# A change to a kernel

A Trainium2 kernel in Tile. Each change is traced through the code before it is run; then its result is given, and at the end why.

## The inputs

The reference program's inputs, by name, type and shape:

~~~text
x: float32 [8, 56, 56, 192]
L0_conv_p_w: float32 [576, 192]
L0_conv_p_b: float32 [576]
L0_conv_q_w: float32 [576, 192]
L0_conv_q_b: float32 [576]
L0_conv_v_w: float32 [576, 192]
L0_conv_v_b: float32 [576]
L0_conv_o_w: float32 [192, 576]
L0_conv_o_b: float32 [192]
L0_conv_slope: float32 [1, 576]
L0_conv_t1_w0: float32 [32, 1]
L0_conv_t1_b0: float32 [32]
L0_conv_t1_ws: float32 [3, 32, 32]
L0_conv_t1_bs: float32 [3, 32]
L0_conv_t1_wo: float32 [576, 32]
L0_conv_t1_bo: float32 [576]
L0_conv_t2_w0: float32 [32, 1]
L0_conv_t2_b0: float32 [32]
L0_conv_t2_ws: float32 [3, 32, 32]
L0_conv_t2_bs: float32 [3, 32]
L0_conv_t2_wo: float32 [576, 32]
L0_conv_t2_bo: float32 [576]
L1_conv_p_w: float32 [576, 192]
L1_conv_p_b: float32 [576]
L1_conv_q_w: float32 [576, 192]
L1_conv_q_b: float32 [576]
L1_conv_v_w: float32 [576, 192]
L1_conv_v_b: float32 [576]
L1_conv_o_w: float32 [192, 576]
L1_conv_o_b: float32 [192]
L1_conv_slope: float32 [1, 576]
L1_conv_t1_w0: float32 [32, 1]
L1_conv_t1_b0: float32 [32]
L1_conv_t1_ws: float32 [3, 32, 32]
L1_conv_t1_bs: float32 [3, 32]
L1_conv_t1_wo: float32 [576, 32]
L1_conv_t1_bo: float32 [576]
L1_conv_t2_w0: float32 [32, 1]
L1_conv_t2_b0: float32 [32]
L1_conv_t2_ws: float32 [3, 32, 32]
L1_conv_t2_bs: float32 [3, 32]
L1_conv_t2_wo: float32 [576, 32]
L1_conv_t2_bo: float32 [576]
L2_conv_dw_kernel: float32 [7, 7, 1, 192]
L2_conv_dw_bias: float32 [192]
L2_conv_ln_gamma: float32 [192]
L2_conv_ln_beta: float32 [192]
L2_conv_w0: float32 [192, 768]
L2_conv_b0: float32 [768]
L2_conv_w1: float32 [768, 192]
L2_conv_b1: float32 [192]
L2_conv_gamma: float32 [192]
L3_conv_Wq: float32 [192, 192]
L3_conv_Wk: float32 [192, 192]
L3_conv_Wv: float32 [192, 192]
L3_conv_Wfc: float32 [192, 192]
L3_conv_bfc: float32 [192]
L3_conv_pos_embedding: float32 [13, 13]
~~~

## The kernel

This version passes the check below. Parts that the changes do not touch are left out, as marked.

~~~python
import math
from contextlib import ExitStack
import numpy as np
import concourse.bacc as bacc
import concourse.bass as bass
import concourse.tile as tile
from concourse import mybir
from concourse.bass_utils import run_bass_kernel_spmd
from concourse.masks import make_identity
F32 = mybir.dt.float32
AF = mybir.ActivationFunctionType
ALU = mybir.AluOpType
AX = mybir.AxisListType
PSUM = bass.MemoryType.PSUM
DRAM = bass.MemoryType.DRAM
ENGINES = {mybir.EngineType.PE, mybir.EngineType.Activation, mybir.EngineType.DVE}
B, H, W, C = 8, 56, 56, 192
T = H * W
HALF = [slice(0, 64), slice(64, 128)]
TT = 448
NT = T // TT
D1 = 576
DC = 64
GN_EPS = 1e-5
def view(ap, offset, dims):
    return bass.AP(ap.tensor, ap.offset + offset, [ap.ap[0], *dims])
class Net:
    def __init__(self, ctx, tc, dram, inputs):
        self.tc, self.nc, self.dram, self.inp = tc, tc.nc, dram, inputs
        nc = self.nc
        self.const = ctx.enter_context(tc.tile_pool(name="const", bufs=1))
        self.ident = self.const.tile([128, 128], F32, name="ident")
        make_identity(nc, self.ident)
        self.pmat = self.const.tile([128, 6, 128], F32, name="pmat")
        nc.sync.dma_start(self.pmat, inputs["pmat"])
        self.gneps = self.const.tile([128, 1], F32, name="gneps")
        nc.gpsimd.memset(self.gneps, GN_EPS)
        ps = ctx.enter_context(tc.tile_pool(name="ps", bufs=4, space=PSUM))
        self.bank2 = lambda: ps.tile([128, 2, 512], F32, name="bank2")
        self.norms = []
    def pair_gn_tile(self, name):
        return self.const.tile([128, B // 2, 3, 2], F32, name=name)
    def pair_gn_finish(self, st, gn, j):
        nc, pool = self.nc, self.const
        mv = pool.tile([128, 3, 2], F32, name="gn_mv", bufs=2)
# ... lines 46 to 60 left out
        mean = pool.tile([128, 3], F32, name="gn_mean", bufs=2)
        nc.vector.tensor_copy(mean, grouped(mv[:, :, 0]))
        dev = pool.tile([128, 3], F32, name="gn_dev", bufs=2)
# ... lines 64 to 67 left out
        std = pool.tile([128, 3], F32, name="gn_std", bufs=2)
        nc.scalar.activation(std, grouped(dev), AF.Sqrt, bias=self.gneps)
        nc.vector.reciprocal(gn[:, j, :, 0], std)
        nc.vector.scalar_tensor_tensor(
            gn[:, j, :, 1], mean, -1.0, gn[:, j, :, 0], ALU.mult, ALU.mult
        )
    def norm_part(self):
        while self.norms:
            try:
                next(self.norms[0])
                return
            except StopIteration:
                self.norms.pop(0)
    def all_norms(self):
        while self.norms:
            self.norm_part()
            if self.norms:
                yield -1.0
    def load_pair(self, to, xs, j, tok):
        self.nc.sync.dma_start(to, xs[j, :, :, tok].rearrange("k p t -> p k t"))
    def store_pair(self, xs, j, tok, of):
        self.nc.gpsimd.dma_start(xs[j, :, :, tok].rearrange("k p t -> p k t"), of)
    def store_samples(self, xs, j, tok, of):
        for s in range(2):
            self.nc.gpsimd.dma_start(xs[j + 4 * s, 0:128, tok], of[:, s, :])
            self.nc.gpsimd.dma_start(xs[j + 4 * s, 128:C, tok], of[HALF[s], 2, :])
    def decay_tables(self, L, p, tables):
        nc, inp = self.nc, self.inp
        tv = p.tile([32, 111], F32, name="tv", bufs=1)
        nc.sync.dma_start(tv, inp["tvec"])
        pows = []
        for c in range(5):
            m = min(128, D1 - 128 * c)
            sl = p.tile([128, 1], F32, name="sl")
# ... lines 102 to 104 left out
            pw = p.tile([128, 64], F32, name="pw", bufs=5)
            nc.gpsimd.memset(pw[:m, 0:1], 1.0)
            n = 1
            while n < 64:
# ... lines 109 to 112 left out
                if n < 64:
                    sq = p.tile([128, 1], F32, name="sl")
# ... lines 115 to 117 left out
        for d in range(2):
            t = f"{L}_t{d + 1}"
            w0 = p.tile([32, 2], F32, name="w0")
            nc.sync.dma_start(w0[:, 0:1], inp[f"{t}_w0"])
            nc.sync.dma_start(w0[:, 1:2], inp[f"{t}_b0"])
            ws = p.tile([32, 3, 32], F32, name="ws")
            nc.sync.dma_start(ws, inp[f"{t}_ws"])
            bs = p.tile([32, 3], F32, name="bs")
            nc.sync.dma_start(bs, inp[f"{t}_bs"])
            wo = p.tile([32, D1], F32, name="wo")
            nc.sync.dma_start(wo, inp[f"{t}_wo"])
            bo = p.tile([128, 5], F32, name="bo")
            nc.sync.dma_start(bo, inp[f"{t}_bo"])
            h = p.tile([32, 111], F32, name="h")
            nc.vector.tensor_scalar(h, tv, w0[:, 0:1], w0[:, 1:2], ALU.mult, ALU.add)
            nc.vector.tensor_scalar(h, h, 0.0, None, ALU.max)
            for i in range(3):
                hp = self.bank2()[:32, 0, :111]
                nc.tensor.matmul(hp, ws[:, i, :], h, start=True, stop=True)
                h = p.tile([32, 111], F32, name="h")
                nc.vector.tensor_scalar(h, hp, bs[:, i : i + 1], 0.0, ALU.add, ALU.max)
            for c in range(5):
                m = min(128, D1 - 128 * c)
                ap = self.bank2()[:, 0, :111]
                nc.tensor.matmul(
                    ap[:m], wo[:, 128 * c : 128 * c + m], h, start=True, stop=True
                )
                a = p.tile([128, 112], F32, name="a")
# ... lines 146 to 157 left out
    def input_stats(self, xs, gn, j0, p):
        nc = self.nc
        for j in (j0, j0 + 1):
            st = self.tp.tile([128, 3, 14, 6], F32, name="st", bufs=2)
            for t in range(NT):
                x = p.tile([128, 3, TT], F32, name="x", bufs=7)
                self.load_pair(x, xs, j, slice(t * TT, (t + 1) * TT))
                for k in range(3):
                    nc.vector.bn_stats(st[:, k, t, :], x[:, k, :])
            self.norms.append(self.pair_gn_finish(st[:, :, :NT], gn, j))
            for more in self.all_norms():
                pass
    def tno_qv(self, L, j0, xs, gn, qv):
        nc, p, inp = self.nc, self.tp, self.inp
        GT = 256
        if j0 == 0:
            self.wq = self.wqp.tile([128, 3, 2 * D1], F32, name="wq", bufs=1)
# ... lines 175 to 177 left out
        def load(g):
            t0, n = g * GT, min(GT, T - g * GT)
            x = p.tile([128, 2, 3, GT], F32, name="t6")
            of = xs[j0 : j0 + 2, :, :, t0 : t0 + n].rearrange("j k p t -> p (j k) t")
            nc.sync.dma_start(x[:, :, :, :n].rearrange("p j k t -> p (j k) t"), of)
            return x, t0, n
        def normalize(x, t0, n):
            for j in range(2):
                for k in range(3):
                    nc.scalar.activation(
                        x[:, j, k, :n],
                        x[:, j, k, :n],
                        AF.Identity,
                        bias=gn[:, j0 + j, k, 1:2],
                        scale=gn[:, j0 + j, k, 0:1],
                    )
        def unit(x, s, m, c0, n, z):
# ... lines 195 to 213 left out
        def multiply(m, n, z, at, c0):
# ... lines 215 to 218 left out
            prod = p.tile([128, 4, DC * 4], F32, name="t4")
# ... lines 220 to 222 left out
            stores[:] = [
                lambda: nc.sync.dma_start(
                    qv[2 * n0 : 2 * n0 + 2 * k, at : at + m, :].rearrange("n t e -> t n e"),
                    prod[:m, :k].rearrange("p n (h e) -> p (n h) e", h=2),
# ... lines 227 to 233 left out
        yield from self.all_norms()
        normalize(*loaded[0])
        late = None
        for g in range(groups):
            x, t0, n = loaded.pop(0)
            for s in range(0, n, 128):
                m = min(128, n - s)
                for c0 in range(0, 2 * D1, 512):
                    k = min(512, 2 * D1 - c0)
                    if late is not None:
                        multiply(*late)
                    if c0 == 1024 and s + 128 >= n and g + 1 < groups:
                        normalize(*loaded[0])
                    z = p.tile([128, 512, 4], F32, name="t8")
                    unit(x, s, m, c0, k, z)
# ... lines 249 to 252 left out
        multiply(*late)
        stores[0]()
    def tno_toeplitz(self, j0, tables, qv, o):
        nc, p = self.nc, self.tz
        PR = H // 2
        def load(n):
            blk, d = divmod(n, 2)
            q = p.tile([128, H, 128], F32, name="q", bufs=2)
            if d == 0:
                for half, eng in ((0, nc.sync), (1, nc.scalar)):
                    of = qv[2 * blk + half, :T].rearrange("(h w) e -> w h e", w=W)
                    eng.dma_start(q[64 * half : 64 * half + W], of)
            else:
                of = qv[2 * blk : 2 * blk + 2].rearrange("n (h w) e -> (n h) (w e)", w=W)
                nc.scalar.dma_start(q.rearrange("p i e -> p (i e)"), of)
            return q
        def matrices(n):
            blk, d = divmod(n, 2)
            tab = tables[d]
            for half in range(2):
                at = tab.offset + (blk * DC + 32 * half) * 112
                src = bass.AP(tab.tensor, at, [[1, H], [112, 32], [1, H]])
                to = self.tms[n % 2][64 * half : 64 * half + H, : 32 * H]
                nc.scalar.dma_start(to.rearrange("p (c w) -> p c w", w=H), src)
        def along(n, q, ot, g):
            tm = self.tms[n % 2]
            pt = self.bank2()
            for j in range(4):
                c = 4 * g + j
                for s in range(2):
                    for r in range(2):
                        rows = slice(64 * r, 64 * r + 56)
                        nc.tensor.matmul(
                            pt[64 * s : 64 * s + 64, r, j * 112 : (j + 1) * 112],
                            tm[rows, c * H : c * H + 64],
                            q[rows, PR * s : PR * s + PR, 4 * c : 4 * c + 4],
                            start=True,
                            stop=True,
                        )
            nc.scalar.copy(
                view(ot, 4 * g, [[112 * 32, 2], [32, 112], [1, 4]]),
                view(pt, 0, [[512, 2], [1, 112], [112, 4]]),
            )
        def turned(d, ot, s, r, i0, n):
            pz = self.bank2().rearrange("p k (i q) -> p (k i) q", q=128)
            for i in range(n):
                at = (r * PR + i0 + i) * 128
                nc.tensor.transpose(pz[:, i, :120], ot[:120, at : at + 128], self.ident[:120, :120])
            if d == 0:
                to = view(s, r * T + i0 * W + 55, [[W, n], [PR * W, 2], [-1, W]])
                nc.vector.tensor_copy(to, view(pz, 0, [[128, n], [64, 2], [1, 56]]))
            else:
                to = view(s, r * T + 55 * W + i0, [[-W, H], [PR, 2], [1, n]])
                nc.vector.tensor_add(to, to, view(pz, 0, [[1, 56], [64, 2], [128, n]]))
        def store(blk, s, half):
            for b in range(4):
                part, row = divmod(blk * DC + 32 * half, 128)
                if part < 4:
                    part += b // 2 * 4
                else:
                    part, row = 8, row + b // 2 * 64
                to = o[j0 + b % 2, part, row : row + 32, :]
                nc.gpsimd.dma_start(to, s[32 * b : 32 * b + 32, half, :])
        NS = 2 * (D1 // DC)
        loaded = []
        for n in range(2):
            loaded.append(load(n))
            matrices(n)
        yield 8.0
        late = []
        for n in range(NS):
            blk, d = divmod(n, 2)
            q = loaded.pop(0)
            ot = p.tile([128, 2 * PR * 128], F32, name="ot", bufs=1)
            if d == 0:
                s = p.tile([128, 2, T], F32, name="s", bufs=1)
            for g in range(8):
                along(n, q, ot, g)
                if g % 4 == 3:
                    if g == 7 and n + 2 < NS:
                        loaded.append(load(n + 2))
                        matrices(n + 2)
                    yield 3.2
                    for f in late:
                        store(*f)
                    late = []
            for u in range(8):
                turned(d, ot, s, u // 4, u % 4 * 7, 7)
                if u % 4 == 3:
                    yield 3.2
                    for f in late:
                        store(*f)
                    late = [(blk, s, u // 4)] if d == 1 else []
        for f in late:
            store(*f)
    def tno_out(self, L, j0, xs, gn, o, ys, gn_next):
        nc, p, inp = self.nc, self.tp, self.inp
        N = 224
        if j0 == 0:
            self.wo = p.tile([128, 2 * D1 + 5 * C + 7], F32, name="wo", bufs=1)
        wo = self.wo
        pw = wo[:, : 2 * D1].rearrange("p (k c) -> p k c", k=2)
        ow = wo[:, 2 * D1 : 2 * D1 + 5 * C].rearrange("p (k c) -> p k c", k=5)
        pb, ob = wo[:, 2 * D1 + 5 * C : -2], wo[:, -2:]
        for to, name in ((pw, "pw"), (ow, "ow"), (pb, "pb"), (ob, "ob")) if j0 == 0 else ():
            nc.sync.dma_start(to, inp[f"{L}_{name}"])
        def load_x(j, t):
            x = p.tile([128, 3, 2 * N], F32, name="t6")
            self.load_pair(x, xs, j, slice(t * N, (t + 2) * N))
            return x
        def load_s(j, t):
            s = p.tile([128, 9, N], F32, name="t8")
            nc.sync.dma_start(s, o[j, :, :, t * N : (t + 1) * N].rearrange("k p t -> p k t"))
            return s
        def normalize(j, x):
            xn = p.tile([128, 3, N], F32, name="t4")
            for k in range(3):
                nc.vector.tensor_scalar(
                    xn[:, k, :], x[:, k, :], gn[:, j, k, 0:1], gn[:, j, k, 1:2], ALU.mult, ALU.add
                )
            return xn
        def step(now, before, after):
            if now:
                xn, s = now[5], now[3]
                gs = [self.bank2() for i in range(2)]
            if before:
                g = before[3]
            P = self.bank2()
            po2, rem = P[:, 0, 256 : 256 + N], P[:, 1, 256 : 256 + N]
            mm = nc.tensor.matmul
            if now:
                for c in range(4):
                    for b in range(2):
                        mm(
                            gs[c // 2][:, b, c % 2 * 256 : c % 2 * 256 + N],
                            pw[:, 0, 128 * c : 128 * c + 128],
                            xn[:, b],
                            start=c % 2 == 0,
                            stop=False,
                        )
            if before:
                for c in range(4):
                    for b in range(2):
                        mm(P[:, b, :N], ow[:, c, 0:128], g[:, 4 * b + c], start=c == 0, stop=False)
            if now:
                for c in range(4):
                    for b in range(2):
                        mm(
                            gs[c // 2][:, b, c % 2 * 256 : c % 2 * 256 + N],
                            pw[HALF[b], 1, 128 * c : 128 * c + 128],
                            xn[HALF[b], 2],
                            start=False,
                            stop=c % 2 == 1,
                        )
            if before:
                for b in range(2):
                    mm(P[:, b, :N], ow[HALF[b], 4, 0:128], g[HALF[b], 8], start=False, stop=b == 1 and not now)
            if now:
                for b in range(2):
                    mm(rem[HALF[b]], pw[:, 0, 512:D1], xn[:, b], start=not before, stop=False)
            if before:
                for c in range(4):
                    for b in range(2):
                        mm(po2[HALF[b]], ow[:, c, 128:C], g[:, 4 * b + c], start=False, stop=False)
            for b in range(2):
                if now:
                    mm(rem[HALF[b]], pw[HALF[b], 1, 512:D1], xn[HALF[b], 2], start=False, stop=True)
                if before:
                    e = 1 - b
                    mm(po2[HALF[e]], ow[HALF[e], 4, 128:C], g[HALF[e], 8], start=False, stop=True)
            if now:
                for i in range(2):
                    pg = p.tile([128, 2, 2, N], F32, name="t4")
                    for c in range(2):
                        nc.scalar.activation(
                            pg[:, c],
                            view(gs[i], c * 256, [[512, 2], [1, N]]),
                            AF.Silu,
                            bias=pb[:, 2 * i + c : 2 * i + c + 1],
                        )
                    gates.append(pg)
            if before:
                j, t, x, g, st, _ = before
                y = g[:, 0:3]
                nc.vector.scalar_tensor_tensor(
                    y[:, 0:2], P[:, :, :N], ob[:, 0:1], x[:, 0:2], ALU.add, ALU.add
                )
                nc.vector.scalar_tensor_tensor(y[:, 2], po2, ob[:, 1:2], x[:, 2], ALU.add, ALU.add)
                self.store_pair(ys, j, slice(t * N, (t + 1) * N), y)
            if now:
                pg = p.tile([128, N], F32, name="t1", bufs=1)
                nc.scalar.activation(pg, rem, AF.Silu, bias=pb[:, 4:5])
                gates.append(pg)
            return normalize(*after) if after else None
        gates = []
        def gate(s):
            for i in range(2):
                to = view(s, 2 * i * N, [[N, 2], [4 * N, 2], [1, N]])
                nc.vector.tensor_mul(to, to, gates[i])
            nc.vector.tensor_mul(s[:, 8], s[:, 8], gates[2])
            gates.clear()
        def numbers(j, t, y, st):
            for k in range(3):
                nc.vector.bn_stats(st[:, k, t, :], y[:, k, :])
            if t == T // N - 1:
                self.norms.append(self.pair_gn_finish(st, gn_next, j))
        tiles = [(j, t) for j in (j0, j0 + 1) for t in range(T // N)]
        before = None
        x2 = load_x(*tiles[0])
        s = load_s(*tiles[0])
        yield 0.0
        xn = normalize(j0, x2[:, :, :N])
        done = None
        for n, (j, t) in enumerate(tiles):
            self.norm_part()
            if before:
                gate(before[3])
            if done:
                numbers(*done)
            if t == 0:
                st = p.tile([128, 3, T // N, 6], F32, name="st", bufs=2)
            x = x2[:, :, t % 2 * N : t % 2 * N + N]
            now = (j, t, x, s, st, xn)
            after = None
            if n + 1 < len(tiles):
                if t % 2 == 0 and n + 2 < len(tiles):
                    x2_next = load_x(*tiles[n + 2])
                s = load_s(*tiles[n + 1])
                if t % 2:
                    x2 = x2_next
                at = (t + 1) % 2 * N
                after = tiles[n + 1][0], x2[:, :, at : at + N]
            xn = step(now, before, after)
            if before:
                done = *before[:2], before[3][:, 0:3], before[4]
            before = now
            yield 10.7
        gate(before[3])
        numbers(*done)
        step(None, before, None)
        numbers(*before[:2], before[3][:, 0:3], before[4])
    @staticmethod
    def weave(lane, steps=None, after=None, given=0.0, lo=0.04, hi=0.92, begin=0.9):
        total, done, gave = sum(t for _, t in lane), 0.0, 0.0
        following = [gen for gen, _ in lane[1:]] + [after]
        for (gen, t), then in zip(lane, following):
            end = done + begin * t
            for dt in gen:
                if dt is None:
                    continue
                if dt < 0:
                    gave += next(steps, 0.0) if steps is not None else 0.0
                done += max(dt, 0.0)
                if done > end and then is not None:
                    if then is after:
                        for more in steps or ():
                            pass
                    if next(then) is not None:
                        then = None
                want = (done / total - lo) / (hi - lo) * given
                while steps is not None and gave < want:
                    more = next(steps, None)
                    if more is None:
                        break
                    gave += max(more, 0.0)
        for more in steps or ():
            pass
    @staticmethod
    def part(gen, t):
        for dt in gen:
            yield dt
            t -= dt
            if t <= 0:
                return
    def tno_layers(self, x0, x1, x2, gn, last):
        tc, nc = self.tc, self.nc
        LS = ("L0", "L1")
        tables = [
            [self.dram.tile([D1, 112], F32, name=f"{L}_tab{d}") for d in range(2)] for L in LS
        ]
        qvs = {
            j0: self.dram.tile([D1 // 32, 64 * W, 128], F32, name=f"qv{j0}") for j0 in (0, 2)
        }
        o = [self.dram.tile([B // 2, 9, 128, T], F32, name=f"{L}_sum") for L in LS]
        x = (x0, x1, x2)
        with ExitStack() as ctx, ExitStack() as wqp:
            self.wqp = wqp.enter_context(tc.tile_pool(name="wqp", bufs=1, side="right"))
            self.tp = ctx.enter_context(tc.tile_pool(name="tp", bufs=3))
            Q = lambda i, j0: self.tno_qv(LS[i], j0, x[i], gn[i], qvs[j0])
            O = lambda i, j0: self.tno_out(LS[i], j0, x[i], gn[i], o[i], x[i + 1], gn[i + 1])
            TZ = lambda i, j0: self.tno_toeplitz(j0, tables[i], qvs[j0], o[i])
            QT, OT, TZT = 25 * 2.25 * 5.3, 28 * 10.7, 8 + 72 * 3.2
            with tc.tile_pool(name="tab", bufs=2) as tab:
                self.input_stats(x0, gn[0], 0, tab)
                self.decay_tables("L0", tab, tables[0])
                first = Q(0, 0)
                for n in range(20):
                    next(first)
                self.input_stats(x0, gn[0], 2, tab)
                none = tab.tile([112, 512], F32, name="none", bufs=1)
                nc.gpsimd.memset(none, 0.0)
                for qv in qvs.values():
                    to = qv[:, T:].rearrange("n (p k) e -> p n (k e)", p=112)
                    nc.gpsimd.dma_start(to, view(none, 0, [[0, D1 // 32], [1, 512]]))
                self.decay_tables("L1", tab, tables[1])
                lanes = [[(first, QT)], [(Q(0, 2), QT)], [(O(0, 0), OT), (Q(1, 0), QT)]]
                lanes += [[(O(0, 2), OT), (Q(1, 2), QT)], [(O(1, 0), OT)], [(O(1, 2), OT)]]
                self.weave(lanes[0], after=lanes[1][0][0])
            in_order = tc.manual_schedule(engines=ENGINES)
            with tc.tile_pool(name="tz", bufs=1) as self.tz, in_order:
                self.tms = []
                for i in range(2):
                    tm = self.tz.tile([120, 32 * H + 8], F32, name=f"tm{i}")
                    nc.gpsimd.memset(tm, 0.0)
                    self.tms.append(tm)
                for n, tz in enumerate((TZ(0, 0), TZ(0, 2), TZ(1, 0), TZ(1, 2))):
                    self.weave(lanes[n + 1], tz, lanes[n + 2][0][0], TZT)
                    if n == 2:
                        wqp.close()
            rest = last()
            with tc.manual_schedule(engines=ENGINES):
                self.weave(lanes[5], **rest)
    HB = 32
    def conv_pool(self, p):
        self.cv = p
        self.xts = []
        for i in range(2):
            xt = p.tile([113, H // 2 + 1, DC, 4], F32, name=f"xt{i}", bufs=1)
            self.nc.gpsimd.memset(xt[96:113], 1.0)
            self.nc.gpsimd.memset(xt[:112, 0], 0.0)
            self.xts.append(xt)
    def conv(self, L, j0, xs, gn, yd):
        nc, p, inp = self.nc, self.cv, self.inp
        PR = H // 2
        PO = PR + 1
        def load(part, t):
            x = p.tile([128, 4, TT], F32, name="x", bufs=2)
            tok = slice(t * TT, (t + 1) * TT)
            if part:
                nc.sync.dma_start(x[:, 0:2], xs[j0 : j0 + 2, 2, :, tok].rearrange("j p t -> p j t"))
            else:
                for j in range(2):
                    of = xs[j0 + j, 0:2, :, tok].rearrange("s p t -> p s t")
                    nc.sync.dma_start(x[:, 2 * j : 2 * j + 2], of)
            return x
        def matrices(i):
            cm = p.tile([128, 4, 4, 112], F32, name="cm", bufs=3)
            nc.sync.dma_start(cm.rearrange("p c k w -> p (c k w)"), inp[f"{L}_cm"][i])
            return cm
        def tokens(part, t, x):
            n = 1 if part else 2
            for i in range(2 * n):
                j, k = (i, 2) if part else (i // 2, i % 2)
                nc.scalar.activation(
                    x[:, i, :],
                    x[:, i, :],
                    AF.Identity,
                    bias=gn[:, j0 + j, k, 1:2],
                    scale=gn[:, j0 + j, k, 0:1],
                )
            for i in range(0, 4, 2):
                pt = self.bank2()
                for r in range(2):
                    for k in range(2 * n):
                        nc.tensor.transpose(
                            pt[:112, r, k * 128 : (k + 1) * 128],
                            x[:, k, (i + r) * 112 : (i + r + 1) * 112],
                            self.ident,
                        )
                for k in range(n):
                    to = self.xts[k][:112, 4 * t + i + 1 : 4 * t + i + 3]
                    of = view(pt[:112], 64 * k, [[512, 2], [1, DC], [64 * n, 4]])
                    if k:
                        nc.scalar.copy(to, of)
                    else:
                        nc.vector.tensor_copy(to, of)
        def group(i, cm, xt, y):
            pc = self.bank2()[:112, 0]
            c = 4 * i % DC
            for e in range(4):
                for n, k in enumerate((1, 2, 0, 3)):
                    m0, m1 = 2 if k == 0 else 0, min(PO, PR + 2 - k)
                    nc.tensor.matmul(
                        pc[:, 128 * e + 4 * m0 : 128 * e + 4 * m1],
                        cm[:113, e, k, :],
                        xt[:, m0 - 1 + k : m1 - 1 + k, c + e, :],
                        start=n == 0 and e == 0,
                        stop=n == 3 and e == 3,
                    )
            nc.scalar.copy(
                view(y, 4 * i % self.HB, [[self.HB, 4 * PO], [1, 4]]),
                view(pc, 0, [[1, 4 * PO], [128, 4]]),
            )
        tiles = [(part, t) for part in range(2) for t in range(NT)]
        xq, cq = [load(*tiles[0])], [matrices(0)]
        yield 0.0
        cq += [matrices(1), matrices(2)]
        done = 0
        def turn():
            nonlocal done
            for t in range(NT):
                if done + 1 < len(tiles):
                    xq.append(load(*tiles[done + 1]))
                part = tiles[done][0]
                tokens(*tiles[done], xq.pop(0))
                done += 1
                yield 0.9 if part else 1.8
        yield from self.all_norms()
        for blk in range(C // DC):
# ... lines 662 to 664 left out
            for i in range(blk * DC // 4, (blk + 1) * DC // 4):
                if 4 * i % self.HB == 0:
                    y = p.tile([112, PO, 4, self.HB], F32, name="y", bufs=1)
# ... lines 668 to 676 left out
    CONV_TIME = NT * (1.8 + 0.9) + C // 4 * 2.1
    MLP_TIME = NT * 2 * 28.4
    def mlp_pool(self, L, p):
        nc, inp = self.nc, self.inp
        self.ml = p
        one = lambda name, shape: p.tile(shape, F32, name=name, bufs=1)
# ... lines 683 to 691 left out
    def mlp(self, xs, yd, ys, gn_next, gnd, second):
        nc, ey = self.nc, self.ey
        HB = self.HB
        NH = C // HB
        Z = (0, 2, 1)
        def load(half, t):
            y = ey.tile([112, NH, 4, 4 * HB], F32, name="y")
            n = 4 * 4 * HB
            of = yd[half][:, :, t * n : (t + 1) * n].rearrange("h p e -> p h e")
            nc.sync.dma_start(y.rearrange("p h m e -> p h (m e)"), of)
            mv = ey.tile([112, 4, 4, 2], F32, name="mv")
            rstd = ey.tile([112, 4, 4], F32, name="rstd")
            return y, mv, rstd
        of = lambda y, m, b: view(y, (m * 4 + b) * HB, [[16 * HB, NH], [1, HB]])
        def stats(y, mv, rstd, m0, m1):
            for m in range(m0, m1):
                for b in range(4):
                    st = ey.tile([112, 6], F32, name="ln_st", bufs=4)
                    nc.vector.bn_stats(st, of(y, m, b))
                    nc.vector.bn_aggr(mv[:, m, b, :], st)
        def root(y, mv, rstd):
            nc.scalar.activation(rstd, mv[:, :, :, 1], AF.Sqrt, bias=lneps[:112])
            nc.vector.reciprocal(rstd, rstd)
        def normalize(to, y, mv, rstd, m0, m1):
            for m in range(m0, m1):
                for b in range(4):
                    for at, h, n in ((192, 4, 2), (256, 0, 4)) if b % 2 else ((0, 0, 6),):
                        nc.vector.tensor_scalar(
                            to[:, m, b // 2, at : at + HB * n].rearrange("p (h c) -> p h c", c=HB),
                            view(y, ((h * 4 + m) * 4 + b) * HB, [[16 * HB, n], [1, HB]]),
                            mv[:, m, b, 0:1],
                            rstd[:, m, b : b + 1],
                            ALU.subtract,
                            ALU.mult,
                        )
        def place():
            return ey.tile([112, 4, 2, 2 * C], F32, name="yn")
        def channels(j, y):
            z = p.tile([128, 3, TT], F32, name="z")
# ... lines 731 to 741 left out
        def expand(z, n):
            h = p.tile([128, 2, 2, TT], F32, name="h", bufs=4)
# ... lines 744 to 761 left out
        def pieces(t):
            return [(0, (8 * t - 1) * W, TT)] if t else [(0, 55 * W, W), (W, 0, TT - W)]
        def residual(t, j):
            x = p.tile([128, 3, TT], F32, name="x")
            for to, at, n in pieces(t):
                self.load_pair(x[:, :, to : to + n], xs, j, slice(at, at + n))
            return x
        def norm(st, j):
            yield from self.pair_gn_finish(st, gn_next, j)
            to = gnd[j // 2]
            for s in range(2):
                at = (j % 2 + 2 * s) * C
                nc.gpsimd.dma_start(to[at : at + 128, :], gn_next[:, j, s, :])
                nc.gpsimd.dma_start(to[at + 128 : at + C, :], gn_next[HALF[s], j, 2, :])
        def finish(t, j, x, o, st):
            nc.vector.tensor_add(x, x, o)
            for k in range(3):
                nc.vector.bn_stats(st[:, k, t, :], x[:, k, :])
            for of, at, n in pieces(t):
                self.store_samples(ys, j, slice(at, at + n), x[:, :, of : of + n])
            if t == NT - 1:
                self.norms.append(norm(st, j))
        tiles = [(half, t) for half in range(2) for t in range(NT)]
        y = load(*tiles[0])
        yield None
        lneps = self.const.tile([128, 1], F32, name="lneps")
# ... lines 788 to 793 left out
        yn = place()
        normalize(yn, *y, 0, 4)
        yield 0.0
        p, w0, b0, w1, vec = self.ml, self.w0, self.b0, self.w1, self.vec
        z = channels(0, yn)
        for i, (half, t) in enumerate(tiles):
            if t == 0:
                sts = [self.const.tile([128, 3, NT, 6], F32, name=f"mst{j}", bufs=1) for j in range(2)]
            ahead = i + 1 < len(tiles)
            for j in range(2):
# ... lines 804 to 809 left out
                for n in range(3):
# ... lines 811 to 815 left out
                    if ahead and j == 1 and n == 0:
                        root(*y)
                        yn = place()
                        normalize(yn, *y, 0, 2)
                    if ahead and j == 1 and n == 1:
                        normalize(yn, *y, 2, 4)
                po = self.bank2()
                for c in range(6):
# ... lines 824 to 827 left out
                o = p.tile([128, 3, TT], F32, name="o", bufs=1)
# ... lines 829 to 845 left out
    def attention(self, L, xs, gn3, gnd, ys, vd):
        nc, tc, inp = self.nc, self.tc, self.inp
        HT = T // 8
        LT, MT = 4 * W, 3 * W
        ST = 2 * W
        HR = HT * 6
        WR = 49
        NG = 3
        p = self.at1
        if True:
            one = lambda name, shape: p.tile(shape, F32, name=name, bufs=1)
            bank2 = self.bank2
            gr = [one(f"gr{i}", [128, 4, 2]) for i in range(2)]
            def load_gr(i):
                for half in HALF:
                    nc.sync.dma_start(gr[i][half], gnd[i].rearrange("(b c) s -> c b s", c=C)[128:C])
# ... lines 862 to 880 left out
            NE = 4
# ... lines 882 to 911 left out
            def load(b, hh):
                ra = p.tile([128, 4, 7, W], F32, name="ra", bufs=3)
                rb = p.tile([128, 4, 4, W], F32, name="rb", bufs=3)
                rows(b, hh, ra, rb, (xs, nc.sync.dma_start), 0)
                return ra, rb
            def normalize(b, ra, rb):
                ja, sa = b % 4, b // 4
                gb = gr[ja // 2][:, ja % 2 + 2 * sa]
                for c, n, c2 in ((3, 53, 0), (0, 3, 53)):
                    nc.vector.tensor_scalar(
                        view(xa, c2, [[W, 28], [1, n]]),
                        view(ra, c, [[W, 28], [1, n]]),
                        gn3[:, ja, sa, 0:1],
                        gn3[:, ja, sa, 1:2],
                        ALU.mult,
                        ALU.add,
                    )
                    nc.scalar.activation(
                        view(xb, c2, [[W, 16], [1, n]]),
                        view(rb, c, [[W, 16], [1, n]]),
                        AF.Identity,
                        bias=gb[:, 1:2],
                        scale=gb[:, 0:1],
                    )
            def project(b, hh):
                v = p.tile([128, 4, 24, 32], F32, name="v", bufs=3)
                tok = lambda i: i * (T // 4) + hh * HT
                for i in range(4):
                    pv = bank2()
                    for s in range(4):
                        nc.tensor.matmul(
# ... lines 943 to 945 left out
                            start=s % 2 == 0,
                            stop=False,
                        )
                    for s in (0, 2, 1, 3):
                        th = s // 2
                        at = i * LT + th * W + s % 2 * ST
                        nc.tensor.matmul(
                            pv[:ST, th, s % 2 * C : (s % 2 + 1) * C],
                            xb[HALF[th], at : at + ST],
                            ws[2][HALF[th], 1, :],
                            start=False,
                            stop=s % 2 == 1,
                        )
                    vs = p.tile([ST, 4, C], F32, name="vs", bufs=2)
# ... lines 960 to 983 left out
                for m in range(2):
                    f = self.at2.tile([128, HR + 16], F32, name=f"f{m}", bufs=2)
                    if m == 0:
                        nc.gpsimd.memset(f[:, HR:], 0.0)
                    for j0 in range(0, 6, 2):
                        pq = bank2()
                        for part in range(2):
                            for j in range(2):
                                for th, n in ((0, LT), (1, MT)):
                                    for i in range(4):
                                        at = 32 * (j0 + j)
                                        nc.tensor.matmul(
                                            pq[32 * i : 32 * i + 32, th, j * LT : j * LT + n],
# ... lines 997 to 1003 left out
                        for th, n in ((0, LT), (1, MT)):
                            to = view(f, th * LT * 6 + j0, [[6, n], [1, 2]])
                            of = view(pq, th * 512, [[1, n], [LT, 2]])
                            if th:
                                nc.scalar.copy(to, of)
                            else:
                                nc.vector.tensor_copy(to, of)
                        if (m, j0) != (1, 4):
                            yield
                    fs.append(f)
                return v, fs[0], fs[1]
            def scores(hh, g, i, qf, kf):
                s = bank2()
                for n in range(8):
                    for half in range(2):
                        for c in range(2):
                            qd = slice(32 * (i + 2 * c), 32 * (i + 2 * c) + 32)
                            u = (16 * g + 8 * half + n) * WR
                            nc.tensor.matmul(
                                s[64 * half : 64 * half + 64, c, n * WR : (n + 1) * WR],
                                qf[qd, u : u + 64],
                                kf[qd, u : u + WR],
                                start=True,
                                stop=True,
                            )
                var = {0: 1, 3: 2}.get((2 * i + 3 * hh + g) % 4, 0)
# ... lines 1030 to 1041 left out
                mx = p.tile([128, 16], F32, name="mx", bufs=6)
# ... lines 1043 to 1046 left out
            def divide(e):
                e3 = e.rearrange("p c n k -> p (c n) k")[:, :, :WR]
                sm = p.tile([128, 16], F32, name="sm", bufs=6)
                nc.vector.tensor_reduce(sm, e3, AX.X, ALU.add)
                nc.vector.reciprocal(sm, sm)
                nc.gpsimd.tensor_mul(e3, e3, view(sm, 0, [[1, 16], [0, WR]]))
            def turned(e, i):
# ... lines 1054 to 1061 left out
                et = self.at2.tile([113, 8, 113], F32, name="et", bufs=3)
# ... lines 1063 to 1068 left out
            def weighted(g, i, et, v, po):
                for m in range(4):
                    for half in range(2):
                        for c in range(2):
                            for par in range(2):
# ... lines 1074 to 1076 left out
                                nc.tensor.matmul(
                                    po[32 * qr : 32 * qr + 32, par, u * WR : (u + 1) * WR],
                                    v[at, qr, 8 * g + u, :],
                                    et[at, 4 * c + m, 64 * half : 64 * half + WR],
                                    start=True,
                                    stop=True,
                                )
            def sixths(g, po, ot, oj):
                nc.vector.tensor_copy(
                    view(ot, 16 * WR * g, [[WR, 2], [2 * WR, 8], [1, WR]]),
                    view(po, 0, [[512, 2], [WR, 8], [1, WR]]),
                )
                t0, t1 = 16 * WR * g // 6, 16 * WR * (g + 1) // 6
                nc.scalar.copy(
                    view(oj, t0, [[HT, 6], [1, t1 - t0]]), view(ot, 6 * t0, [[1, 6], [6, t1 - t0]])
                )
            def out(b, hh, ra, rb, oj):
                for k, raw, n in ((0, ra, 7), (1, rb, 4)):
# ... lines 1095 to 1117 left out
                    if k == 0:
                        yield
                rows(b, hh, ra, rb, (ys, lambda t, d: nc.sync.dma_start(d, t)), 1)
            def step(gen):
                try:
                    next(gen)
                except StopIteration as end:
                    return end.value
                return None
            units = [(b, hh) for b in (0, 1, 4, 5, 2, 3, 6, 7) for hh in range(2)]
            raws = {0: load(*units[0])}
            yield 0.0
            normalize(units[0][0], *raws[0])
            raws[1] = load(*units[1])
            gen = project(*units[0])
# ... lines 1133 to 1136 left out
            for i in range(NE):
                e = self.at2.tile([128, 2, 8, 64], F32, name=f"e{i}", bufs=1)
# ... lines 1139 to 1141 left out
            while now is None:
                now = step(gen)
            normalize(units[1][0], *raws[1])
            late = None
            order = ((0, 0, 0, 0), (0, 1, 0, 1), (0, 0, 0, 0))
            for n in range(len(units) + 1):
# ... lines 1148 to 1152 left out
                for g in range(NG):
                    if g == 1 and n:
                        outs = out(*units[n - 1], *raws.pop(n - 1), oj)
                    def give(at):
                        if order[g][at] and outs is not None:
                            step(outs)
                        elif not order[g][at] and gen is not None:
                            return step(gen)
                        return now
                    es = []
                    for i in range(2):
# ... lines 1164 to 1167 left out
                        if n < len(units):
                            divide(es[i])
                    if late is not None:
                        g_late, es_late, v_late = late
                        ets = [turned(e, i) for i, e in enumerate(es_late)]
                    now = give(2)
                    if late is not None:
                        if g_late == 0:
                            ot = self.at2.tile([128, HR], F32, name="ot", bufs=1)
                            oj = self.at2.tile([128, 6, HT], F32, name="oj", bufs=1)
                        po = bank2()
                        weighted(g_late, 0, ets[0], v_late, po)
                    now = give(3)
                    if late is not None:
                        weighted(g_late, 1, ets[1], v_late, po)
                        sixths(g_late, po, ot, oj)
# ... lines 1184 to 1190 left out
                    if g == 2 and n + 2 < len(units):
                        normalize(units[n + 2][0], *raws[n + 2])
def acts(dram, name, shape=(C, T)):
    return [dram.tile(list(shape), F32, name=f"{name}_{b}") for b in range(B)]
def _col5(v):
    return np.concatenate([v, np.zeros(64, v.dtype)]).reshape(5, 128).T
def pairs(x):
    a, b = x[: B // 2], x[B // 2 :]
    return np.stack([a[:, :128], b[:, :128], np.concatenate([a[:, 128:], b[:, 128:]], 1)], 1)
def tno_arrays(L, g):
    a = {}
    lay = lambda n: np.stack([g(f"q_{n}").T, g(f"v_{n}").T], -2).reshape(-1, 2, D1 // DC, DC)
    flat = lambda v: v.swapaxes(1, 2).reshape(-1, 2 * D1)
    twice = lambda v: np.stack([v[:128], np.concatenate([v[128:], v[128:]])], 1)
    a[f"{L}_qv"] = twice(flat(lay("w")))
    a[f"{L}_qvb"] = np.broadcast_to(flat(lay("b")), (128, 2 * D1))
# ... lines 1207 to 1221 left out
def convnext_arrays(L, g):
    twice = lambda v: np.stack([v[:128], np.concatenate([v[128:], v[128:]])], 1)
    dwk = g("dw_kernel").reshape(7, 7, C)
    cm = np.zeros((C, 4, 2, W, 2, W), np.float32)
    at = np.arange(W)
# ... lines 1227 to 1234 left out
    cm = cm.reshape(C // 4, 4, 4, 112, 112).transpose(0, 3, 1, 2, 4).reshape(C // 4, 112, -1)
# ... lines 1236 to 1245 left out
def attention_arrays(L, g):
    twice = lambda v: np.stack([v[:128], np.concatenate([v[128:], v[128:]])], 1)
    a = {f"{L}_{n}": twice(g(n)) for n in ("Wq", "Wk", "Wv")}
    a[f"{L}_Wfc"] = g("Wfc")
    a[f"{L}_bfc"] = twice(g("bfc")[:, None])[:, :, 0]
    at = np.arange(49)
    by = at[None] // 7 - at[:, None] // 7 + 6, at[None] % 7 - at[:, None] % 7 + 6
    pos = np.zeros((128, 49), np.float32)
    pos[0:49] = pos[64:113] = g("pos_embedding")[by]
    a[f"{L}_pos"] = pos
    return a
def masks():
    off = np.float32(-1e30)
    at = np.arange(49)
    parted = lambda late: np.where(late[:, None] == late[None], np.float32(0.0), off)
    lower, right = parted(at // 7 >= 4), parted(at % 7 >= 4)
    m = np.zeros((128, 3, 8, 49), np.float32)
    m[0:49, 1, 7] = right
    m[64:113, 2] = lower[:, None]
    return m
def const_arrays():
    lag = np.arange(111)
    tvec = np.where(lag < 55, -(lag + 1), lag - 55).astype(np.float32)
    at = np.arange(128)
    parts = [(at * 0, at), (at * 0 + 1, at), (at // 64, 128 + at % 64)]
    same = lambda i, o: (parts[i][0][:, None] == parts[o][0]) & (
        parts[i][1][:, None] // 6 == parts[o][1] // 6
    )
# ... lines 1274 to 1280 left out
def kernel(**inputs):
    g = lambda L: lambda n: np.asarray(inputs[f"{L}_conv_{n}"])
    x = np.asarray(inputs["x"])
    arrays = {
# ... lines 1285 to 1291 left out
    arrays = {f"in_{n}": np.ascontiguousarray(a) for n, a in arrays.items()}
    nc = bacc.Bacc("TRN2", target_bir_lowering=False, num_devices=1)
    inp = {
        n[3:]: nc.dram_tensor(n, a.shape, F32, kind="ExternalInput").ap() for n, a in arrays.items()
    }
    out = nc.dram_tensor("out", (B, C, T), F32, kind="ExternalOutput").ap()
    with tile.TileContext(nc) as tc, ExitStack() as ctx:
        dram = ctx.enter_context(tc.tile_pool(name="dram", bufs=1, space=DRAM))
        net = Net(ctx, tc, dram, inp)
        gn = [net.pair_gn_tile(f"gn{i}") for i in range(4)]
        gnd = [dram.tile([B // 2 * C, 2], F32, name=f"gnd{i}") for i in range(2)]
        x0 = inp["x"]
        x1, x2 = (dram.tile([B // 2, 3, 128, T], F32, name=f"x{i}") for i in (1, 2))
        x3 = dram.tile([B, C, T], F32, name="x3")
        vd = acts(dram, "vd", (T, C))
        yd = [dram.tile([C // net.HB, 112, H // 2 * 4 * net.HB], F32, name=f"yd{j0}") for j0 in (0, 2)]
        convs = [net.conv("L2", j0, x2, gn[2], yd[j0 // 2]) for j0 in (0, 2)]
        def second():
            for more in convs[1]:
                pass
        mlp = net.mlp(x2, yd, x3, gn[3], gnd, second)
        pool = lambda name, **kw: tc.tile_pool(name=name, reuse_waits="tile", **kw)
        with ExitStack() as right, ExitStack() as cv:
            def last():
                net.ey = right.enter_context(pool("ey", bufs=1, side="right"))
                net.conv_pool(cv.enter_context(pool("cv", bufs=2, side="right")))
                return dict(
                    steps=convs[0], after=mlp, given=net.CONV_TIME, lo=0.08, hi=0.8, begin=0.82
                )
            net.tno_layers(x0, x1, x2, gn, last)
            with pool("ml", bufs=2) as ml:
                net.mlp_pool("L2", ml)
# ... lines 1324 to 1329 left out
                net.at1 = right.enter_context(pool("at1", bufs=2, side="right"))
                attention = net.attention("L3", x3, gn[3], gnd, [out[b] for b in range(B)], vd)
                def head():
                    for dt in attention:
                        if dt is None:
                            return
                        yield dt
# ... lines 1337 to 1345 left out
~~~

## The check

Each version is built for the chip and then run in the instruction-level simulator with its race detector on. The run must end, and the outputs must be finite and agree with the reference within bounds. A version can fail by a data race, a semaphore race, a deadlock, NaN or inf, wrong values, a read of memory that it has not written, or a refusal by the build. The simulator fills memory that was never written with NaN and refuses most reads of bytes that still belong to an earlier tile. Tile gives a tile its slot at its first write; tiles of one tag take their slots in the order in which the code first writes them, while other ready work may be reordered; a deadlock over slots is found when the kernel is built. The race detector takes semaphore waits and drains, with what follows from them, as order. Queue order serves between TensorE's matmuls and transposes, except in the row-tile case below; on another engine it does not order a compute instruction's write after an earlier compute instruction's read, whatever the distance. It also counts as data races, when nothing orders them, two engines on one PSUM bank and 32-partition quadrant, reads included; two matmuls from different row tiles of one tiling mode into one bank and quadrant; and two Pool instructions in which different Q7 cores both read or both write the same 16 partitions, the cores being counted from each operand's start partition. A wait on an engine's compute instruction covers its earlier compute instructions. Most reads of SBUF or PSUM bytes last written under another tensor's name are refused, padding included.

## Change 1, to the kernel above

~~~diff
--- before.py
+++ after.py
@@ -460,8 +460,9 @@
         before = None
         x2 = load_x(*tiles[0])
         s = load_s(*tiles[0])
+        yield None
+        xn = normalize(j0, x2[:, :, :N])
         yield 0.0
-        xn = normalize(j0, x2[:, :, :N])
         done = None
         for n, (j, t) in enumerate(tiles):
             self.norm_part()
~~~

### Trace

1. The diff has one hunk, in `tno_out`.
   - After `x2 = load_x(*tiles[0])` and `s = load_s(*tiles[0])` the generator now yields `None`.
   - `xn = normalize(j0, x2[:, :, :N])` moves in front of `yield 0.0`. It touches pool `tp`: tag "t4" (written, 3 slots), tag "t6" (read) and `gn`. Shapes and indices are unchanged.

2. Who consumes the new yields? `weave` has `if dt is None: continue` for the running generator, and for the following one `if next(then) is not None: then = None`. Before the change the first `next(then)` returned 0.0 and ended the prefetch after the loads. Now the first returns `None`, so `then` stays set. At the running generator's next yield, `next(then)` runs `normalize` and returns 0.0. The normalize therefore moves into the previous lane, one yield after the loads.

3. Are the values in `gn` ready that early?
   - O(0,0) and O(0,2) read gn[0], which `input_stats` fills before the lanes.
   - O(1,0) reads gn[1] rows 0 and 1. They come from O(0,0), whose last norm Q(1,0) drains by `yield from self.all_norms()` in lane 2.
   - O(1,2) reads rows 2 and 3, whose last norm is drained the same way by Q(1,2) in lane 3. Its prefetch is in lane 4.
   Every row is written earlier in program order, under the same name, so the values are sound.

4. Is a "t4" slot free at the new place when the previous generator is a Q? This concerns O(0,0), O(0,2) and O(1,0). The held `xn` takes one of three slots, and Q's `prod = p.tile([128, 4, DC * 4], ...)` rotates in the other two. The printed `stores[:] = [...]` keeps one store pending. The body of `multiply` is partly left out, but one pending `prod` and one new one fit in two slots. No failure is shown here.

5. The remaining prefetch is O(1,2), in lane 4, where the running generator is O(1,0), another `tno_out`. Lane 4 has one entry, OT = 28 * 10.7 = 299.6, and `end` = 0.9 * 299.6 = 269.64. The sum after 25 steps is 267.5, and after 26 it is 278.2. So the yield of n = 25 drains `steps` and performs the loads (`None`). The yield of n = 26 (done 288.9) performs `normalize`. One more trip, n = 27, and the tail are still to come.

6. Which "t4" tiles are live at the yield of n = 26? Step 26 wrote two gates, `pg = p.tile([128, 2, 2, N], F32, name="t4")`, appended to `gates`. It ended with `return normalize(*after)`, which wrote xn for tile 27. The third gate has tag "t1". So "t4" holds pg0(26), pg1(26) and xn(27): three tiles in `bufs=3`. The earlier xn(26) has already given its slot within that rotation: its last matmuls were in step 26, and xn(27) or a gate took the place.

7. Could one of the three be released before the new normalize?
   - pg0(26) and pg1(26) are last read by `nc.vector.tensor_mul(to, to, gates[i])` in `gate(before[3])`, which runs at the start of trip 27, after the yield.
   - xn(27) is last read by the matmuls `pw[HALF[b], 1, 512:D1], xn[HALF[b], 2]` of step 27.
   All of these come later in program order than the new normalize.

8. Can the engines reorder around that? The lane runs under `tc.manual_schedule(engines=ENGINES)`, and ENGINES names PE, Activation and DVE. The new `nc.vector.tensor_scalar` of normalize is on DVE, as are the gate multiplications, so the gates stand behind it on that engine.

9. Could PE free xn(27) without DVE? In step 27 the first matmuls on xn(27) can go. Next in PE order come `mm(P[:, b, :N], ow[:, c, 0:128], g[:, 4 * b + c], ...)`, and `g` is the `s` that the gate multiplications write. Only after them come the last reads of xn(27). So PE waits for the gate on DVE, DVE's gate stands behind normalize, and normalize waits for a slot that only the gate or those matmuls release. The cycle is closed.

10. Does the unchanged position avoid this? There, normalize ran at the start of lane 5, after lane 4's `gate(before[3])` and `step(None, before, None)`, with all "t4" tiles of O(1,0) past their last reads. This agrees with a passing version at `bufs=3`.

11. Remaining places: the "t6" and "t8" loads keep their old position at the yield of n = 25. The moved instruction keeps its engine and operands, SBUF to SBUF on DVE, so no operand rule is broken, and no PSUM bank or space total changes.

12. Weighing: data, ranges and operands close, while the slot cycle in lane 4 is certain on an in-order DVE and shows up when the kernel is built. The forecast is a deadlock over the "t4" slots.

Verdict before the run: it deadlocks (chance of passing: 4 in 100).

### Result

The version deadlocked.

~~~text
DeadlockException: Deadlock detected!
Tile t4_29739 (needed by I-29740, InstTensorScalarPtr from kernel.py::370) is waiting for a slot of tag 't4' (without tag= or offset=, a tile's tag is its name) of pool 'tp' (bufs=3); all of that tag's slots are held by t4_29724, t4_29727, t4_29735.
Tile t6_29989 (needed by I-29990, InstDMACopy from kernel.py::87) is waiting for a slot of tag 't6' (without tag= or offset=, a tile's tag is its name) of pool 'tp' (bufs=3); all of that tag's slots are held by t6_29280, t6_29669, t6_29870.
Tile t8_29679 (needed by I-29680, InstDMACopy from kernel.py::365) is waiting for a slot of tag 't8' (without tag= or offset=, a tile's tag is its name) of pool 'tp' (bufs=3); all of that tag's slots are held by t8_29282, t8_29529, t8_29671.
Tile x_30089 (needed by I-30090, InstDMACopy from kernel.py::597) is waiting for a slot of tag 'x' (without tag= or offset=, a tile's tag is its name) of pool 'cv' (bufs=2); all of that tag's slots are held by x_30051, x_30060.
Tile cm_30415 (needed by I-30416, InstDMACopy from kernel.py::601) is waiting for a slot of tag 'cm' (without tag= or offset=, a tile's tag is its name) of pool 'cv' (bufs=3); all of that tag's slots are held by cm_30054, cm_30056, cm_30058.
If the tiles on a line above must be live at the same time, raise bufs= for their tag or give some of them another tag.
  line 1299, in kernel: with tile.TileContext(nc) as tc, ExitStack() as ctx:
~~~

## Trying a fix

Steps 6 to 9 found this fault: `t4_29739`, `kernel.py::370`, is the new `xn`, and `t4_29724`, `t4_29727`, `t4_29735` are both gates of step 26 and `xn` for tile 27. A repair must move this normalize behind step 27.

~~~diff
--- before.py
+++ after.py
@@ -461,4 +461,5 @@
         x2 = load_x(*tiles[0])
         s = load_s(*tiles[0])
+        yield None
         yield None
         xn = normalize(j0, x2[:, :, :N])
~~~

The loads stay at the yield of n = 25, the second `None` uses n = 26, and normalize runs at n = 27. There only two gates of step 27 hold "t4"; that step writes no further `xn`, and `step(None, before, None)` takes no "t4" tile. Normalize stays in the previous lane and no space is added. After a Q it moves one yield later, where the left-out lines of `multiply` and `tno_qv` leave a small risk. Chance of passing: 90 in 100.

The patched version passed the check.

The run confirms that the deadlock is gone; it was not run on a chip. The patch cures the fault: normalize stays in lane 4, at the yield of n = 27. It gives up one yield of the earlier start in all four uses. "A repair must move this normalize behind step 27" is too strong, since the message offers more `bufs=` or another tag. "both gates of step 26" omits the third, which has tag "t1". The forecast left a risk on left-out lines.

## Why change 1 failed

The rule that decides the case: on an engine kept in order, a write that waits for a slot must not stand in front of the reads that release that slot, directly or through another engine. It comes from the message, which shows the tag full, and from the code's order under `manual_schedule(engines=ENGINES)`. Before the change these lines were protected because normalize followed `yield 0.0` and so ran in lane 5.

On a chip. The build stops while the instructions are being ordered, so no program exists and nothing reaches a chip.

The trace in hindsight. The forecast was right by the right cause. Steps 5 to 9 decided it and hold: 25 × 10.7 = 267.5, 26 × 10.7 = 278.2 and 27 × 10.7 = 288.9 recount correctly against 269.64.

Step 4 rested partly on the left-out body of `multiply`. The patched version keeps a normalize in the previous lane for O(0,0), O(0,2) and O(1,0), one yield later than the failing version. Its pass supports steps 3 and 4 there. At the earlier yield the message gives evidence: it names no other waiting "t4" tile, and the tiles that hold the tag are those of lane 4. The wait for a "t8" slot was not foreseen, though it does not change the cause.

To carry over. When a first write to a rotating tag is moved earlier across generators woven on an in-order engine, count the tag's live tiles at the exact yield. If they fill the tag, check whether at least one of them can be released without a read that stands behind the new write, on that engine or through another engine that waits for it.
